# A change to a kernel

A Trainium2 kernel in raw Bass. Each change is traced through the code before it is run; then its result is given, and at the end why.

## The inputs

The reference program's inputs, by name, type and shape:

~~~text
x: float32 [8, 512, 2048]
itok_B_3_7: int32 [8]
L0_cond_weight: float32 [8, 2048, 2048]
L0_ffn_W_res: float32 [16, 2048]
L0_ffn_W_pre: float32 [4, 2048]
L0_ffn_W_post: float32 [4, 2048]
L0_ffn_H_res_base: float32 [4, 4]
L0_ffn_H_pre_base: float32 [4]
L0_ffn_H_post_base: float32 [4]
L0_ffn_gate: float32 [1]
L0_ffn_W_branch: float32 [512, 512]
~~~

## The kernel

This version passes the check below. Parts that the changes do not touch are left out, as marked.

~~~python
from contextlib import ExitStack
import numpy as np
import concourse.bass as bass
from concourse import mybir
F32 = mybir.dt.float32
F32R = mybir.dt.float32r
I32 = mybir.dt.int32
ACT = mybir.ActivationFunctionType
ALU = mybir.AluOpType
AX = mybir.AxisListType.X
P = 128
BATCHES, TOKENS, DIM = 8, 512, 2048
ADAPTERS = 8
STREAMS = 4
C = DIM // STREAMS
TILES = TOKENS // P
CHUNKS = DIM // P
UNIT_CHUNKS = 2
PASS_UNITS = CHUNKS // UNIT_CHUNKS
UNITS = STREAMS * PASS_UNITS
LO_SLOTS = 4
HI_SLOTS = 4
AHEAD = 2
NRES = STREAMS * STREAMS
NLOGIT = NRES + 2 * STREAMS
GATE = NLOGIT
MIX_PAIRS = TILES * 2
OUT_SLOTS = 4
RMS_EPS = 1.1920929e-07
TAU = 0.1
BLOCKS = 2
FAST = 24
FIRST_X = 3
CONSTANTS_AT = 6
WARM_UP = 40
VECTOR_SUBS = (0, 1)
GPSIMD_SUBS = tuple(U for U in range(UNITS) if U not in VECTOR_SUBS)
VS, GS = len(VECTOR_SUBS), len(GPSIMD_SUBS)
TURN_AT = {True: (0, 1, 2, 3), False: (1, 5, 8, 11)}
PROJECT_AT = {True: (1, 2, 3, 4), False: (4, 8, 11, 15)}
SPLIT_AT = {True: (0, 0, 1, 1), False: (1, 3, 4, 6)}
GATHER_AT = 5
RMS_AT = 0
STATS_AT = 3
BLOCK_AT = (3, 12)
FAST_AT = ((5, 12), (13, 20))
FINAL_AT = 20
PRE_AT = (8, 12, 16, 24)
PRE_T_AT = (10, 14, 23, 26)
PRE_SPLIT_AT = (11, 15, 24, 27)
Y_AT = (13, 17, 25, 28)
MIX_AT = (21, 22, 24, 25, 26, 27, 29, 30)
RESIDUAL_AT = (14, 15, 16, 17, 24, 25, 26, 27)
STORE_AT = (23, 24, 26, 27, 28, 29, 31, 31)
DVE_STEPS = 404 + BLOCKS * FAST * 6
ASKS, DONES = 9, 10
END_VECTOR = (((0, 0), (0, 1)), ((1, 0), (1, 1)), ((2, 0), (2, 1)), ((3, 0),))
END_TENSOR = ((0, 2), (1, 2), (2, 2), (3, 1), (3, 2))
END_GPSIMD_TERMS = TILES * STREAMS - 2
PARTS = 2
W_PARTS = X_PARTS = UNIT_CHUNKS * PARTS
ROWMAX, LOG, SUM, COLMAX, A, B, INV = range(7)
def build(nc, xt, xn, wt, ids, wall, base, wb, out):
    ctx = ExitStack()
    with ctx:
        def sb(name, shape, dt=F32):
            return ctx.enter_context(nc.sbuf_tensor(name, shape, dt))
        def ps(name, shape):
            return ctx.enter_context(nc.psum_tensor(name, shape, F32))
        def sem(name):
            return ctx.enter_context(nc.semaphore(name))
        def raw_and_low(name, shape):
            place = nc.sbuf_base
            raw = sb(name + "_raw", shape)
            assert nc.sbuf_base - place == int(np.prod(shape[1:])) * 4
            return raw, nc.alloc_sbuf_tensor_at(name + "_lo", shape, F32R, offset=place)
        x_hi = sb("x_hi", [P, CHUNKS, TOKENS], F32R)
        x_raw, x_lo = raw_and_low("x", [P, CHUNKS, TOKENS])
        w_raw, w_lo = raw_and_low("w", [P, LO_SLOTS, UNIT_CHUNKS, C])
        w_hi = sb("w_hi", [P, HI_SLOTS, UNIT_CHUNKS, C], F32R)
        cond = sb("cond", [P, 2, STREAMS, TILES, C])
        piece = sb("piece", [P, OUT_SLOTS, 2, C])
        cond_t = sb("cond_t", [P, 2, TOKENS], F32R)
        xpre = sb("xpre", [P, C])
# ... lines 85 to 90 left out
        ident = sb("ident", [P, P])
# ... lines 92 to 98 left out
        gate = sb("gate", [P, 3])
        end_out = x_raw
        end_c, end_term = cond[:, 1, :, :, :], cond[:, 0, :, :, :]
        end_diagonal = w_raw[:].rearrange("p s k c -> p (s k) c")
        assert BATCHES % 2 == 0 and CHUNKS == TILES * STREAMS and LO_SLOTS * UNIT_CHUNKS >= len(END_TENSOR)
        acc = [ps(f"acc{t}", [P, C]) for t in range(TILES)]
        logit_ps = ps("logit_ps", [P, C])
        turn_ps = ps("turn_ps", [P, C])
        y_ps = [ps(f"y_ps{i}", [P, C]) for i in range(2)]
        end_bank = acc + [y_ps[0]]
        w_in = [sem(f"w_in{i}") for i in range(LO_SLOTS)]
        x_in = [sem(f"x_in{i}") for i in range(PASS_UNITS)]
        base_in, wall_in, wb_in = sem("base_in"), sem("wall_in"), sem("wb_in")
        const_hi, const_ready = sem("const_hi"), sem("const_ready")
        ident_zero, ident_ready = sem("ident_zero"), sem("ident_ready")
        w_hi_ready = sem("w_hi_ready")
        w_lo_vector, w_lo_gpsimd = sem("w_lo_vector"), sem("w_lo_gpsimd")
        x_hi_ready, x_lo_ready = sem("x_hi_ready"), sem("x_lo_ready")
        unit_done = sem("unit_done")
        acc_done = sem("acc_done")
# ... lines 119 to 136 left out
        mixed = sem("mixed")
        residual_in = [sem(f"residual_in{i}") for i in range(OUT_SLOTS)]
        stored = [sem(f"stored{i}") for i in range(OUT_SLOTS)]
        block = ctx.enter_context(nc.Block())
        def wait_unit(eng, b, unit):
            n, u = divmod(unit, PASS_UNITS)
            if isinstance(b, int) and b * UNITS + unit < 0:
                return
            if u < PASS_UNITS - 1:
                eng.wait_ge(unit_done, (b * STREAMS + n) * (PASS_UNITS - 1) + u + 1)
            else:
                eng.wait_ge(acc_done, (b * STREAMS + n + 1) * TILES)
        def turned_jobs(plan, n, at):
            return [k for k, when in enumerate(plan[n == 0]) if when == at]
        def batches(eng, body, ending):
            for b in range(BATCHES):
                body(b, b % 2, b > 0)
            ending()
        @block.sync
        def _(sp):
            def index(value):
                return value if isinstance(value, int) else sp.snap(value)
            def adapter_of(b):
                return sp.value_load(ids[0:1, bass.ds(b, 1)], min_val=0, max_val=ADAPTERS - 1)
            def load_weights(adapter, b, unit):
                slot = unit % LO_SLOTS
                place = index(adapter * UNITS + unit % UNITS)
                wait_unit(sp, b, unit - LO_SLOTS)
                sp.dma_start(w_raw[:, slot, :, :],
                             wt[bass.ds(place, 1), :, :]
                             .rearrange("a p (k c) -> (a p) k c", k=UNIT_CHUNKS)
                             ).then_inc(w_in[slot], 16)
            def load_x(b, u, pieces_of=None):
                place = index(b * PASS_UNITS + u)
                if pieces_of is not None:
                    count = index(pieces_of * 2 * 16)
                wait_unit(sp, b - 1, 3 * PASS_UNITS + u)
                if pieces_of is not None:
                    for slot in range(OUT_SLOTS):
                        sp.wait_ge(stored[slot], count)
                sp.dma_start(x_raw[:, 2 * u:2 * u + 2, :],
                             xt[bass.ds(place, 1), :, :]
                             .rearrange("a p (k s) -> (a p) k s", k=UNIT_CHUNKS)
                             ).then_inc(x_in[u], 16)
            def load_last_residual(q):
                wait_unit(sp, BATCHES - 1, 3 * PASS_UNITS + q)
                sp.dma_start(end_out[:, 2 * q:2 * q + 2, :], rows(xn, (BATCHES - 1) * MIX_PAIRS + q)
                             ).then_inc(x_in[q], 16)
            def ending():
                load_last_residual(MIX_PAIRS - 1)
                for q in range(MIX_PAIRS):
                    t, p = divmod(q, 2)
                    streams = [(t, 2 * p), (t, 2 * p + 1)]
                    for n, group in enumerate(END_VECTOR):
                        if group[0] in streams:
                            sp.wait_ge(mixed, 1 + (BATCHES - 1) * MIX_PAIRS + n + 1)
                    for n, stream in enumerate(END_TENSOR):
                        if stream in streams:
                            sp.wait_ge(summed_copied, n + 1)
                    if q == MIX_PAIRS - 1:
                        sp.wait_ge(mixed, 1 + (BATCHES - 1) * MIX_PAIRS + len(END_VECTOR) + 1)
                    elif p == 1:
                        sp.wait_ge(terms_added, (t + 1) * STREAMS)
                    sp.dma_start(rows(out, (BATCHES - 1) * MIX_PAIRS + q),
                                 end_out[:, 2 * q:2 * q + 2, :]).then_inc(stored[q % OUT_SLOTS], 16)
            def rows(t, place):
                return t[bass.ds(place, 1), :, :].rearrange("a p (s c) -> (a p) s c", s=2)
            def body(b, parity, end):
                last = isinstance(b, int) and b == BATCHES - 1
                adapter = adapter_of(b)
                if not end:
                    for u in range(PASS_UNITS):
                        load_x(b, u)
                        if u < AHEAD + 2:
                            load_weights(adapter, b, u)
                        if u == 0:
                            sp.dma_start(base_sb[:], base.to_broadcast([P, NLOGIT + 1])
                                         ).then_inc(base_in, 16)
                    sp.dma_start(wall_raw, wall).then_inc(wall_in, 16)
                    sp.dma_start(wb_raw, wb).then_inc(wb_in, 16)
                else:
                    load_x(b, PASS_UNITS - 1)
                for U in range(UNITS):
                    unit = U + AHEAD + 1
                    if unit < UNITS and (end or U > 0):
                        load_weights(adapter, b, unit)
                    if not last:
                        if unit == UNITS - 1:
                            following = adapter_of(b + 1)
                        if unit >= UNITS:
                            load_weights(following, b, unit)
                    for q in range(MIX_PAIRS):
                        slot, use = q % OUT_SLOTS, q // OUT_SLOTS
                        if end and U == STORE_AT[q]:
                            place = index((b - 1) * MIX_PAIRS + q)
                            sp.wait_ge(mixed, 1 + (b - 1) * MIX_PAIRS + q + 1)
                            sp.dma_start(rows(out, place), piece[:, slot, :, :]
                                         ).then_inc(stored[slot], 16)
                        if end and U == RESIDUAL_AT[q]:
                            place = index((b - 1) * MIX_PAIRS + q)
                            if use > 0:
                                sp.wait_ge(stored[slot], ((b - 1) * 2 + 1) * 16)
                            sp.dma_start(piece[:, slot, :, :], rows(xn, place)
                                         ).then_inc(residual_in[slot], 16)
                    if not last and U > 3 * PASS_UNITS:
                        load_x(b + 1, U - 3 * PASS_UNITS - 1,
                               pieces_of=b if end and U == UNITS - 1 else None)
                    if last and U > 3 * PASS_UNITS:
                        load_last_residual(U - 3 * PASS_UNITS - 1)
            batches(sp, body, ending)
            for slot in range(OUT_SLOTS):
                sp.wait_ge(stored[slot], BATCHES * 2 * 16)
        @block.gpsimd
        def _(pool):
            nc.gpsimd.memset(ident[:], 0.0).then_inc(ident_zero, 1)
            pool.wait_ge(ident_zero, 1)
            nc.gpsimd.affine_select(out=ident[:], in_=ident[:], compare_op=ALU.not_equal,
                                    fill=1.0, base=0, pattern=[[-1, P]],
                                    channel_multiplier=1).then_inc(ident_ready, 1)
            def w_low(b, unit):
                pool.wait_ge(w_hi_ready, b * UNITS + unit + 1)
                lo, hi = unit % LO_SLOTS, unit % HI_SLOTS
                for k in range(UNIT_CHUNKS):
                    for part in range(PARTS):
                        cols = slice(part * C // PARTS, (part + 1) * C // PARTS)
                        nc.gpsimd.tensor_tensor(w_lo[:, lo, k, cols], w_raw[:, lo, k, cols],
                                                w_hi[:, hi, k, cols].bitcast(F32), ALU.subtract
                                                ).then_inc(w_lo_gpsimd, 1)
            def x_low(b, u):
                pool.wait_ge(x_hi_ready, b * PASS_UNITS + u + 1)
                for k in range(2 * u, 2 * u + 2):
                    for part in range(PARTS):
                        cols = slice(part * TOKENS // PARTS, (part + 1) * TOKENS // PARTS)
                        nc.gpsimd.tensor_tensor(x_lo[:, k, cols], x_raw[:, k, cols],
                                                x_hi[:, k, cols].bitcast(F32), ALU.subtract
                                                ).then_inc(x_lo_ready, 1)
            def ending():
                first_tile = (BATCHES - 1) * TILES
                def pre_low(t):
                    pool.wait_ge(pre_hi_ready, first_tile + t + 1)
                    pool.wait_ge(pre_copied, t + 1)
                    nc.gpsimd.tensor_tensor(xpre_t[:, 1, :], xpre[:],
                                            xpre_t[:, 0, :].bitcast(F32), ALU.subtract
                                            ).then_inc(pre_lo_ready, 1)
                def add_y(t):
                    for i in range(STREAMS):
                        plane = t * STREAMS + i
                        pool.wait_ge(x_in[plane // 2], (BATCHES + 1) * 16)
                        pool.wait_ge(y_weighed, plane + 1)
                        nc.gpsimd.tensor_tensor(end_out[:, plane, :], end_out[:, plane, :],
                                                end_term[:, i, t, :], ALU.add
                                                ).then_inc(base_added, 1)
                def mix_stream(t):
                    plane = (t + 1) * STREAMS - 1
                    pool.wait_ge(base_added, plane + 1)
                    for j in range(min(STREAMS, END_GPSIMD_TERMS - t * STREAMS)):
                        pool.wait_ge(terms_ready, t * STREAMS + j + 1)
                        if j > 0:
                            pool.wait_ge(terms_added, t * STREAMS + j)
                        nc.gpsimd.tensor_tensor(end_out[:, plane, :], end_out[:, plane, :],
                                                end_term[:, j, t, :], ALU.add
                                                ).then_inc(terms_added, 1)
# ... lines 299 to 305 left out
            def body(b, parity, end):
                last = isinstance(b, int) and b == BATCHES - 1
                for U in range(UNITS):
                    if U + AHEAD in GPSIMD_SUBS:
                        w_low(b, U + AHEAD)
                    if end and U < 2:
                        x_low(b, PASS_UNITS - 2 + U)
                    if U >= 3 * PASS_UNITS + 2 and not last:
                        x_low(b + 1, U - 3 * PASS_UNITS - 2)
            batches(pool, body, ending)
        @block.scalar
        def _(act):
            nc.scalar.preload_act_table_set("natural_log_exp_and_others")
            def w_high(b, unit):
                act.wait_ge(w_in[unit % LO_SLOTS],
                            (b * (UNITS // LO_SLOTS) + unit // LO_SLOTS + 1) * 16)
                wait_unit(act, b, unit - HI_SLOTS)
                nc.scalar.activation(w_hi[:, unit % HI_SLOTS, :, :],
                                     w_raw[:, unit % LO_SLOTS, :, :], ACT.Copy
                                     ).then_inc(w_hi_ready, 1)
            def x_high(b, u):
                act.wait_ge(x_in[u], (b + 1) * 16)
                ks = slice(2 * u, 2 * u + 2)
                nc.scalar.activation(x_hi[:, ks, :], x_raw[:, ks, :], ACT.Copy
                                     ).then_inc(x_hi_ready, 1)
            def evacuate(b, parity, n, t):
# ... lines 332 to 335 left out
                if n == 0 and not (isinstance(b, int) and b < 2):
                    act.wait_ge(mixed, 1 + (b - 1) * MIX_PAIRS)
                nc.scalar.activation(cond[:, parity, n, t, :], acc[t][:], ACT.Copy
                                     ).then_inc(cond_ready, 1)
# ... lines 340 to 342 left out
            def tile_of_previous_pass(b, parity, n, t):
                if n > 0:
                    evacuate(b, parity, n - 1, t)
                else:
                    evacuate(b - 1, 1 - parity, STREAMS - 1, t)
            def ending():
# ... lines 349 to 351 left out
                def weigh(o, i, weight, signal):
                    nc.scalar.activation(o, i, ACT.Copy, scale=weight).then_inc(signal, 1)
                def split_pre(t):
                    act.wait_ge(pre_turned, first_tile + t + 1)
                    if t > 0:
                        act.wait_ge(y_ready, first_tile + t)
                    nc.scalar.activation(xpre_t[:, 0, :], y_ps[t % 2][:], ACT.Copy
                                         ).then_inc(pre_hi_ready, 1)
                    if t > 0:
                        act.wait_ge(pre_lo_ready, first_tile + t)
                    nc.scalar.activation(xpre[:], y_ps[t % 2][:], ACT.Copy
                                         ).then_inc(pre_copied, 1)
                def weigh_streams(t):
                    for j in range(STREAMS):
                        weigh(end_term[:, j, t, :], end_c[:, j, t, :],
                              logit[:, t, NRES + j:NRES + j + 1], pre_weighed)
                def weigh_y(t):
                    act.wait_ge(y_ready, first_tile + t + 1)
                    for i in range(STREAMS):
                        weigh(end_term[:, i, t, :], acc[t][:],
                              logit[:, t, NRES + STREAMS + i:NRES + STREAMS + i + 1], y_weighed)
                def mix_weight(t, i, j):
                    return kern[:, t * NRES + i * STREAMS + j:][:, 0:1]
                def diagonal(n, j):
                    t, i = END_TENSOR[n]
                    weigh(end_diagonal[:, n, j * P:(j + 1) * P], ident[:],
                          mix_weight(t, i, j), diagonal_ready)
                def term(t, j):
                    if j == 0:
                        act.wait_ge(base_added, (t + 1) * STREAMS)
                    weigh(end_term[:, j, t, :], end_c[:, j, t, :], mix_weight(t, 3, j),
                          terms_ready)
                def copy_sum(n):
                    t, i = END_TENSOR[n]
                    act.wait_ge(summed, n + 1)
                    nc.scalar.activation(end_out[:, t * STREAMS + i, :], end_bank[n][:], ACT.Copy
                                         ).then_inc(summed_copied, 1)
                act.wait_ge(acc_done, job + TILES)
                nc.scalar.activation(cond[:, 1, STREAMS - 1, TILES - 1, :], acc[TILES - 1][:],
                                     ACT.Copy).then_inc(cond_ready, 1)
                for k in range(C // P):
                    act.wait_ge(turn_done, job + k + 1)
# ... lines 394 to 428 left out
            def split_turned(job):
                act.wait_ge(turn_done, job + 1)
                if not (isinstance(job, int) and job == 0):
                    act.wait_ge(project_done, job)
                nc.scalar.activation(cond_t[:, 0, :], turn_ps[:], ACT.Copy
                                     ).then_inc(cond_hi_ready, 1)
            def answer(asked, o, i, func, scale=1.0):
                act.wait_ge(act_ask, asked)
                nc.scalar.activation(o, i, func, scale=scale).then_inc(act_done, 1)
            def copy_logits(b):
                act.wait_ge(project_done, b * STREAMS * TILES)
                nc.scalar.activation(xpre[0:2 * NLOGIT, :], logit_ps[0:2 * NLOGIT, :],
                                     ACT.Copy).then_inc(logit_copied, 1)
            def answer_rms(asks, dones):
                answer(asks + 1, vec[:, 1, 0:TILES], vec[:, 0, 0:TILES], ACT.Ln)
                act.wait_ge(act_done, dones + 1)
                nc.scalar.activation(vec[:, 2, 0:TILES], vec[:, 1, 0:TILES], ACT.Exp,
                                     scale=-0.5).then_inc(act_done, 1)
            def answer_softmaxes(asks):
                heads = logit[:, :, NRES:NLOGIT]
                answer(asks + 2, heads, heads, ACT.Exp)
            def answer_log_step(asks, k):
                ask = asks + (3 if k == 0 else 6)
                if k > 0:
                    answer(ask, vec[:, LOG, :], vec[:, SUM, :], ACT.Ln)
                    ask = ask + 1
                answer(ask, work[:], work[:], ACT.Exp)
                answer(ask + 1, vec[:, LOG, :], vec[:, SUM, :], ACT.Ln)
                answer(ask + 2, work[:], work[:], ACT.Exp)
            def body(b, parity, end):
                last = isinstance(b, int) and b == BATCHES - 1
                if not end:
                    for u in range(FIRST_X):
                        x_high(b, u)
                        if u < AHEAD:
                            w_high(b, u)
                asks, dones = (b - 1) * ASKS, (b - 1) * DONES
                for U in range(UNITS):
                    n, u = divmod(U, PASS_UNITS)
                    if u == 0 and (n > 0 or end):
                        tile_of_previous_pass(b, parity, n, TILES - 1)
                    if U + AHEAD < UNITS:
                        w_high(b, U + AHEAD)
                    elif not last:
                        w_high(b + 1, U + AHEAD - UNITS)
                    for k in turned_jobs(SPLIT_AT, n, u):
                        if n > 0 or end:
                            split_turned((b * STREAMS + n - 1) * TILES + k)
                    if end and U == RMS_AT:
                        answer_rms(asks, dones)
                    if end and U == STATS_AT - 1:
                        copy_logits(b)
                    if end and U < 2:
                        x_high(b, PASS_UNITS - 2 + U)
                    if not last and U >= 3 * PASS_UNITS + 2:
                        x_high(b + 1, U - 3 * PASS_UNITS - 2)
                    if not end and U + AHEAD in range(FIRST_X, PASS_UNITS):
                        x_high(b, U + AHEAD)
                    if not end and U == CONSTANTS_AT:
                        act.wait_ge(wall_in, 16)
                        nc.scalar.activation(wall_sb[:, :, 0:NLOGIT], wall_raw, ACT.Copy
                                             ).then_inc(const_hi, 1)
                        act.wait_ge(wb_in, 16)
                        nc.scalar.activation(wb_sb[:, 0, :, :], wb_raw, ACT.Copy
                                             ).then_inc(const_hi, 1)
                        act.wait_ge(base_in, 16)
                        nc.scalar.activation(gate[:, 0:1], base_sb[:, GATE:GATE + 1], ACT.Exp,
                                             scale=-1.0).then_inc(gate_exp, 1)
                    if end and U == STATS_AT:
                        answer_softmaxes(asks)
                    if end and U in BLOCK_AT:
                        answer_log_step(asks, BLOCK_AT.index(U))
                    for t in range(TILES):
                        if end and U == PRE_SPLIT_AT[t]:
                            act.wait_ge(pre_turned, (b - 1) * TILES + t + 1)
                            if t > 0:
                                act.wait_ge(y_ready, (b - 1) * TILES + t)
                            nc.scalar.activation(xpre_t[:, 0, :], y_ps[t % 2][:], ACT.Copy
                                                 ).then_inc(pre_hi_ready, 1)
                    if u == PASS_UNITS - 1:
                        for t in range(TILES - 1):
                            evacuate(b, parity, n, t)
            batches(act, body, ending)
        @block.vector
        def _(dve):
            def w_low(b, unit):
                dve.wait_ge(w_hi_ready, b * UNITS + unit + 1)
                lo, hi = unit % LO_SLOTS, unit % HI_SLOTS
                nc.vector.tensor_tensor(w_lo[:, lo, :, :], w_raw[:, lo, :, :],
                                        w_hi[:, hi, :, :].bitcast(F32), ALU.subtract
                                        ).then_inc(w_lo_vector, 1)
            def x_low(b, u):
                dve.wait_ge(x_hi_ready, b * PASS_UNITS + u + 1)
                ks = slice(2 * u, 2 * u + 2)
                nc.vector.tensor_tensor(x_lo[:, ks, :], x_raw[:, ks, :],
                                        x_hi[:, ks, :].bitcast(F32), ALU.subtract
                                        ).then_inc(x_lo_ready, X_PARTS)
            def constants():
                dve.wait_ge(const_hi, 2)
                nc.vector.tensor_tensor(wall_sb[:, :, NLOGIT:2 * NLOGIT], wall_raw,
                                        wall_sb[:, :, 0:NLOGIT].bitcast(F32), ALU.subtract
                                        ).then_inc(const_ready, 1)
                nc.vector.tensor_tensor(wb_sb[:, 1, :, :], wb_raw,
                                        wb_sb[:, 0, :, :].bitcast(F32), ALU.subtract
                                        ).then_inc(const_ready, 1)
                dve.wait_ge(ident_ready, 1)
                nc.vector.tensor_tensor(pair_sum[:], ident[0:2 * NLOGIT, 0:NLOGIT],
                                        ident[0:2 * NLOGIT, NLOGIT:2 * NLOGIT], ALU.add
# ... lines 537 to 546 left out
            def turned_low(job):
                dve.wait_ge(cond_hi_ready, job + 1)
                nc.vector.tensor_tensor(cond_t[:, 1, :], turn_ps[:],
                                        cond_t[:, 0, :].bitcast(F32), ALU.subtract
                                        ).then_inc(cond_lo_ready, 1)
            def body(b, parity, end, alone=False):
# ... lines 553 to 556 left out
                def mark(ins):
                    ins.then_inc(step, 1)
                    count[0] += 1
                    return count[0]
                def after(number):
                    dve.wait_ge(step, c * DVE_STEPS + number)
                def link(ins):
                    after(mark(ins))
                asked = [0, 0]
                def ask(ins, dones=1):
                    ins.then_inc(act_ask, 1)
                    asked[1] += dones
                    dve.wait_ge(act_done, c * DONES + asked[1])
# ... lines 570 to 579 left out
                def small(k):
                    return vec[:, k, :].rearrange("p (t i) -> p t i", i=STREAMS)
                def over_rows(k):
                    return small(k).unsqueeze(3).to_broadcast([P, TILES, STREAMS, STREAMS])
                def over_columns(k):
                    return small(k).unsqueeze(2).to_broadcast([P, TILES, STREAMS, STREAMS])
                def mean_square():
                    dve.wait_ge(acc_free, b * STREAMS * TILES)
                    link(reduce(vec[:, 0, 0:TILES], ssq[:], AX, ALU.add))
                    nc.vector.tensor_scalar(vec[:, 0, 0:TILES], vec[:, 0, 0:TILES], 1.0 / DIM,
                                            RMS_EPS, ALU.mult, ALU.add).then_inc(act_ask, 1)
                    asked[1] += 2
# ... lines 592 to 612 left out
                def softmaxes():
                    dve.wait_ge(act_done, c * DONES + asked[1] - 1)
                    link(reduce(head, heads, AX, ALU.add))
                    link(nc.vector.reciprocal(vec[:, A, 0:2 * TILES], vec[:, A, 0:2 * TILES]))
                    link(tt(heads, heads, head_b, ALU.mult))
# ... lines 618 to 671 left out
                def pre(t):
                    if t > 0:
                        dve.wait_ge(pre_turned, c * TILES + t)
                    for j in range(STREAMS):
                        weight = logit[:, t, NRES + j:NRES + j + 1]
# ... lines 677 to 687 left out
                def pre_low(t):
                    dve.wait_ge(pre_hi_ready, c * TILES + t + 1)
                    nc.vector.tensor_tensor(xpre_t[:, 1, :], y_ps[t % 2][:],
                                            xpre_t[:, 0, :].bitcast(F32), ALU.subtract
                                            ).then_inc(pre_lo_ready, 1)
                def mix(t, p):
                    q = 2 * t + p
                    slot = q % OUT_SLOTS
                    dve.wait_ge(residual_in[slot], (c * 2 + q // OUT_SLOTS + 1) * 16)
                    written = [0, 0]
                    for j in range(STREAMS + 1):
                        for s in range(2):
                            i = 2 * p + s
                            if j < STREAMS:
                                source = cond[:, 1 - parity, j, t, :]
                                weight = kern[:, t * NRES + i * STREAMS + j:][:, 0:1]
                            else:
                                source = y_ps[t % 2][:]
                                weight = logit[:, t, NRES + STREAMS + i:][:, 0:1]
                                if s == 0:
                                    dve.wait_ge(y_ready, c * TILES + t + 1)
                            if j > 0:
                                after(written[s])
                            ins = nc.vector.scalar_tensor_tensor(
                                out=piece[:, slot, s, :], in0=source, scalar=weight,
                                in1=piece[:, slot, s, :], op0=ALU.mult, op1=ALU.add)
                            if j == STREAMS and s == 1:
                                ins.then_inc(mixed, 1)
                            else:
                                written[s] = mark(ins)
                def share_ending():
# ... lines 719 to 732 left out
                    def add_term(t, i, j):
                        plane = end_out[:, t * STREAMS + i, :]
                        return nc.vector.scalar_tensor_tensor(
                            out=plane, in0=end_c[:, j, t, :],
                            scalar=kern[:, t * NRES + i * STREAMS + j:][:, 0:1],
                            in1=plane, op0=ALU.mult, op1=ALU.add)
                    for group in END_VECTOR:
                        dve.wait_ge(base_added, max(t * STREAMS + i for t, i in group) + 1)
                        written = {}
                        for j in range(STREAMS):
                            for stream in group:
# ... lines 744 to 748 left out
                                else:
                                    written[stream] = mark(ins)
                    dve.wait_ge(terms_added, END_GPSIMD_TERMS)
                    for k in range(END_GPSIMD_TERMS, TILES * STREAMS):
                        ins = add_term(TILES - 1, STREAMS - 1, k % STREAMS)
                        if k < TILES * STREAMS - 1:
                            link(ins)
                        else:
                            ins.then_inc(mixed, 1)
                if alone:
                    share_ending()
# ... lines 760 to 764 left out
                            w_low(b, u)
                for U in range(UNITS):
                    n, u = divmod(U, PASS_UNITS)
                    if U + AHEAD in VECTOR_SUBS:
                        w_low(b, U + AHEAD)
                    if not last and U + AHEAD >= UNITS:
                        w_low(b + 1, U + AHEAD - UNITS)
                    if first and U + AHEAD in range(FIRST_X, PASS_UNITS):
                        x_low(b, U + AHEAD)
                    if first and U == CONSTANTS_AT:
# ... lines 775 to 806 left out
        def _(pe):
            def half_unit(b, U, half):
                n, u = divmod(U, PASS_UNITS)
                if half:
                    pass
                elif U in VECTOR_SUBS:
                    pe.wait_ge(w_lo_vector, b * VS + VECTOR_SUBS.index(U) + 1)
                else:
                    pe.wait_ge(w_lo_gpsimd, (b * GS + GPSIMD_SUBS.index(U) + 1) * W_PARTS)
                if n == 0 and not half:
                    pe.wait_ge(x_lo_ready, (b * PASS_UNITS + u + 1) * X_PARTS)
                for t in range(half * TILES // 2, (half + 1) * TILES // 2):
                    if u == 0 and not (n == 0 and isinstance(b, int) and b == 0):
                        pe.wait_ge(acc_free, (b * STREAMS + n - 1) * TILES + t + 1)
                    rows = slice(t * P, (t + 1) * P)
                    for k in range(UNIT_CHUNKS):
# ... lines 823 to 833 left out
            def turn(source, plane_job, k):
                if k == 0:
                    pe.wait_ge(cond_ready, plane_job + TILES)
                if not (isinstance(plane_job, int) and plane_job + k == 0):
                    pe.wait_ge(cond_lo_ready, plane_job + k)
                for t in range(TILES):
                    mm = nc.tensor.transpose(turn_ps[:, t * P:(t + 1) * P],
                                             source[:, t, k * P:(k + 1) * P], ident[:])
                mm.then_inc(turn_done, 1)
            def project(n, k, job, parts=cond_t):
                pe.wait_ge(cond_lo_ready, job + 1)
                chunk = n * (C // P) + k
                nc.tensor.matmul(logit_ps[0:2 * NLOGIT, :], wall_sb[:, chunk, :],
                                 parts[:, 0, :], start=(chunk == 0), stop=False,
                                 skip_group_check=True)
                mm = nc.tensor.matmul(logit_ps[0:NLOGIT, :], wall_sb[:, chunk, 0:NLOGIT],
                                      parts[:, 1, :], start=False, stop=(chunk == CHUNKS - 1),
                                      skip_group_check=True)
                mm.then_inc(project_done, 1)
            def gather(b):
                pe.wait_ge(logit_copied, b)
                for t in range(TILES):
                    mm = nc.tensor.matmul(turn_ps[:, t * NLOGIT:(t + 1) * NLOGIT],
                                          xpre[0:2 * NLOGIT, t * P:(t + 1) * P], pair_sum[:],
                                          start=True, stop=True)
                mm.then_inc(logit_gathered, 1)
            def turn_pre(c, t):
                tile = c * TILES + t
                pe.wait_ge(pre_ready, tile + 1)
                pe.wait_ge(mixed, 1 + c * MIX_PAIRS + max(0, t - 1) * 2)
                for k in range(C // P):
                    cols = slice(k * P, (k + 1) * P)
                    mm = nc.tensor.transpose(y_ps[t % 2][:, cols], xpre[:, cols], ident[:])
                mm.then_inc(pre_turned, 1)
            def branch(c, t, bank):
                pe.wait_ge(pre_lo_ready, c * TILES + t + 1)
                for k in range(C // P):
                    cols = slice(k * P, (k + 1) * P)
                    high, low = xpre_t[:, 0, cols], xpre_t[:, 1, cols]
                    for m, (stationary, half) in enumerate(((high, 0), (high, 1), (low, 0))):
                        mm = nc.tensor.matmul(bank[:], stationary, wb_sb[:, half, k, :],
                                              start=(k == 0 and m == 0),
                                              stop=(k == C // P - 1 and m == 2))
                mm.then_inc(y_ready, 1)
            def ending():
# ... lines 879 to 909 left out
                gather(BATCHES)
                pe.wait_ge(acc_free, BATCHES * STREAMS * TILES)
                turn_terms(0)
                for t in range(TILES):
# ... lines 914 to 916 left out
                for n, (t, i) in enumerate(END_TENSOR):
                    pe.wait_ge(base_added, (t + 1) * STREAMS)
                    nc.tensor.matmul(end_bank[n][:], ident[:], end_out[:, t * STREAMS + i, :],
                                     start=True, stop=False)
                for n, (t, i) in enumerate(END_TENSOR):
                    for j in range(STREAMS):
                        pe.wait_ge(diagonal_ready, n * STREAMS + j + 1)
                        mm = nc.tensor.matmul(end_bank[n][:],
                                              end_diagonal[:, n, j * P:(j + 1) * P],
                                              end_c[:, j, t, :], start=False,
                                              stop=(j == STREAMS - 1))
                    mm.then_inc(summed, 1)
            def body(b, parity, end):
                for H in range(2 * UNITS):
                    U, half = divmod(H, 2)
                    n = U // PASS_UNITS
                    half_unit(b, U, half)
                    if n > 0 or end:
                        job = (b * STREAMS + n - 1) * TILES
                        plane, side = (n - 1, parity) if n > 0 else (STREAMS - 1, 1 - parity)
                        at = H % (2 * PASS_UNITS)
                        for k in turned_jobs(PROJECT_AT, n, at):
                            project(plane, k, job + k)
                        for k in turned_jobs(TURN_AT, n, at):
                            if n == 1 and k == 0 and not end:
                                pe.wait_ge(const_ready, 3)
                            if n == 1 and k == 0 and end:
                                pe.wait_ge(stats_read, b)
                            turn(cond[:, side, plane, :, :], job, k)
                    if end and H == GATHER_AT:
                        gather(b)
                    for t in range(TILES):
                        if end and half and U == PRE_T_AT[t]:
                            turn_pre(b - 1, t)
                        if end and half and U == Y_AT[t]:
                            branch(b - 1, t, y_ps[t % 2])
# ... lines 953 to 956 left out
def kernel(x, itok_B_3_7, L0_cond_weight, L0_ffn_W_res, L0_ffn_W_pre, L0_ffn_W_post,
# ... lines 958 to 980 left out
    args = [nc.dram_tensor(name, a.shape, mybir.dt.from_np(a.dtype), kind="ExternalInput").ap()
            for name, a in arrays.items()]
    out = nc.dram_tensor("out", (BATCHES * MIX_PAIRS, P, 2 * C), F32, kind="ExternalOutput").ap()
# ... lines 984 to 988 left out
~~~

## The check

Each version is built for the chip and then run in the instruction-level simulator with its race detector on. The run must end, and the outputs must be finite and agree with the reference within bounds. A version can fail by a data race, a semaphore race, a deadlock, NaN or inf, wrong values, a read of memory that it has not written, or a refusal by the build. The simulator fills memory that was never written with NaN and refuses most reads of bytes that still belong to an earlier tile.

## Change 1, to the kernel above

~~~diff
--- before.py
+++ after.py
@@ -25,7 +25,7 @@
 NLOGIT = NRES + 2 * STREAMS
 GATE = NLOGIT
 MIX_PAIRS = TILES * 2
-OUT_SLOTS = 4
+OUT_SLOTS = 3
 RMS_EPS = 1.1920929e-07
 TAU = 0.1
 BLOCKS = 2
@@ -33,9 +33,7 @@
 FIRST_X = 3
 CONSTANTS_AT = 6
 WARM_UP = 40
-VECTOR_SUBS = (0, 1)
-GPSIMD_SUBS = tuple(U for U in range(UNITS) if U not in VECTOR_SUBS)
-VS, GS = len(VECTOR_SUBS), len(GPSIMD_SUBS)
+VECTOR_SUBS = 2
 TURN_AT = {True: (0, 1, 2, 3), False: (1, 5, 8, 11)}
 PROJECT_AT = {True: (1, 2, 3, 4), False: (4, 8, 11, 15)}
 SPLIT_AT = {True: (0, 0, 1, 1), False: (1, 3, 4, 6)}
@@ -50,7 +48,7 @@
 PRE_SPLIT_AT = (11, 15, 24, 27)
 Y_AT = (13, 17, 25, 28)
 MIX_AT = (21, 22, 24, 25, 26, 27, 29, 30)
-RESIDUAL_AT = (14, 15, 16, 17, 24, 25, 26, 27)
+RESIDUAL_AT = (14, 15, 16, 24, 25, 26, 28, 29)
 STORE_AT = (23, 24, 26, 27, 28, 29, 31, 31)
 DVE_STEPS = 404 + BLOCKS * FAST * 6
 ASKS, DONES = 9, 10
@@ -58,7 +56,7 @@
 END_TENSOR = ((0, 2), (1, 2), (2, 2), (3, 1), (3, 2))
 END_GPSIMD_TERMS = TILES * STREAMS - 2
 PARTS = 2
-W_PARTS = X_PARTS = UNIT_CHUNKS * PARTS
+X_PARTS = UNIT_CHUNKS * PARTS
 ROWMAX, LOG, SUM, COLMAX, A, B, INV = range(7)
 def build(nc, xt, xn, wt, ids, wall, base, wb, out):
     ctx = ExitStack()
@@ -78,6 +76,7 @@
         x_raw, x_lo = raw_and_low("x", [P, CHUNKS, TOKENS])
         w_raw, w_lo = raw_and_low("w", [P, LO_SLOTS, UNIT_CHUNKS, C])
         w_hi = sb("w_hi", [P, HI_SLOTS, UNIT_CHUNKS, C], F32R)
+        w_neg = sb("w_neg", [P, UNIT_CHUNKS, C])
         cond = sb("cond", [P, 2, STREAMS, TILES, C])
         piece = sb("piece", [P, OUT_SLOTS, 2, C])
         cond_t = sb("cond_t", [P, 2, TOKENS], F32R)
@@ -112,7 +111,8 @@
         const_hi, const_ready = sem("const_hi"), sem("const_ready")
         ident_zero, ident_ready = sem("ident_zero"), sem("ident_ready")
         w_hi_ready = sem("w_hi_ready")
-        w_lo_vector, w_lo_gpsimd = sem("w_lo_vector"), sem("w_lo_gpsimd")
+        w_lo_vector, w_neg_ready = sem("w_lo_vector"), sem("w_neg_ready")
+        w_lo_in = [sem(f"w_lo_in{i}") for i in range(LO_SLOTS)]
         x_hi_ready, x_lo_ready = sem("x_hi_ready"), sem("x_lo_ready")
         unit_done = sem("unit_done")
         acc_done = sem("acc_done")
@@ -137,6 +137,7 @@
         mixed = sem("mixed")
         residual_in = [sem(f"residual_in{i}") for i in range(OUT_SLOTS)]
         stored = [sem(f"stored{i}") for i in range(OUT_SLOTS)]
+        end_stored = sem("end_stored")
         block = ctx.enter_context(nc.Block())
         def wait_unit(eng, b, unit):
             n, u = divmod(unit, PASS_UNITS)
@@ -146,6 +147,10 @@
                 eng.wait_ge(unit_done, (b * STREAMS + n) * (PASS_UNITS - 1) + u + 1)
             else:
                 eng.wait_ge(acc_done, (b * STREAMS + n + 1) * TILES)
+        def low_landed(eng, number):
+            slot, before = number % LO_SLOTS, sum(k % LO_SLOTS == number % LO_SLOTS
+                                                  for k in range(VECTOR_SUBS))
+            eng.wait_ge(w_lo_in[slot], (number // LO_SLOTS + 1 - before) * 16)
         def turned_jobs(plan, n, at):
             return [k for k, when in enumerate(plan[n == 0]) if when == at]
         def batches(eng, body, ending):
@@ -166,14 +171,9 @@
                              wt[bass.ds(place, 1), :, :]
                              .rearrange("a p (k c) -> (a p) k c", k=UNIT_CHUNKS)
                              ).then_inc(w_in[slot], 16)
-            def load_x(b, u, pieces_of=None):
+            def load_x(b, u):
                 place = index(b * PASS_UNITS + u)
-                if pieces_of is not None:
-                    count = index(pieces_of * 2 * 16)
                 wait_unit(sp, b - 1, 3 * PASS_UNITS + u)
-                if pieces_of is not None:
-                    for slot in range(OUT_SLOTS):
-                        sp.wait_ge(stored[slot], count)
                 sp.dma_start(x_raw[:, 2 * u:2 * u + 2, :],
                              xt[bass.ds(place, 1), :, :]
                              .rearrange("a p (k s) -> (a p) k s", k=UNIT_CHUNKS)
@@ -198,7 +198,7 @@
                     elif p == 1:
                         sp.wait_ge(terms_added, (t + 1) * STREAMS)
                     sp.dma_start(rows(out, (BATCHES - 1) * MIX_PAIRS + q),
-                                 end_out[:, 2 * q:2 * q + 2, :]).then_inc(stored[q % OUT_SLOTS], 16)
+                                 end_out[:, 2 * q:2 * q + 2, :]).then_inc(end_stored, 16)
             def rows(t, place):
                 return t[bass.ds(place, 1), :, :].rearrange("a p (s c) -> (a p) s c", s=2)
             def body(b, parity, end):
@@ -226,26 +226,26 @@
                         if unit >= UNITS:
                             load_weights(following, b, unit)
                     for q in range(MIX_PAIRS):
-                        slot, use = q % OUT_SLOTS, q // OUT_SLOTS
+                        place = (b - 1) * MIX_PAIRS + q
+                        slot, use = place % OUT_SLOTS, place // OUT_SLOTS
                         if end and U == STORE_AT[q]:
-                            place = index((b - 1) * MIX_PAIRS + q)
-                            sp.wait_ge(mixed, 1 + (b - 1) * MIX_PAIRS + q + 1)
+                            sp.wait_ge(mixed, 1 + place + 1)
                             sp.dma_start(rows(out, place), piece[:, slot, :, :]
                                          ).then_inc(stored[slot], 16)
                         if end and U == RESIDUAL_AT[q]:
-                            place = index((b - 1) * MIX_PAIRS + q)
                             if use > 0:
-                                sp.wait_ge(stored[slot], ((b - 1) * 2 + 1) * 16)
+                                sp.wait_ge(stored[slot], use * 16)
                             sp.dma_start(piece[:, slot, :, :], rows(xn, place)
                                          ).then_inc(residual_in[slot], 16)
                     if not last and U > 3 * PASS_UNITS:
-                        load_x(b + 1, U - 3 * PASS_UNITS - 1,
-                               pieces_of=b if end and U == UNITS - 1 else None)
+                        load_x(b + 1, U - 3 * PASS_UNITS - 1)
                     if last and U > 3 * PASS_UNITS:
                         load_last_residual(U - 3 * PASS_UNITS - 1)
             batches(sp, body, ending)
+            pairs = (BATCHES - 1) * MIX_PAIRS
             for slot in range(OUT_SLOTS):
-                sp.wait_ge(stored[slot], BATCHES * 2 * 16)
+                sp.wait_ge(stored[slot], len(range(slot, pairs, OUT_SLOTS)) * 16)
+            sp.wait_ge(end_stored, MIX_PAIRS * 16)
         @block.gpsimd
         def _(pool):
             nc.gpsimd.memset(ident[:], 0.0).then_inc(ident_zero, 1)
@@ -254,14 +254,10 @@
                                     fill=1.0, base=0, pattern=[[-1, P]],
                                     channel_multiplier=1).then_inc(ident_ready, 1)
             def w_low(b, unit):
-                pool.wait_ge(w_hi_ready, b * UNITS + unit + 1)
-                lo, hi = unit % LO_SLOTS, unit % HI_SLOTS
-                for k in range(UNIT_CHUNKS):
-                    for part in range(PARTS):
-                        cols = slice(part * C // PARTS, (part + 1) * C // PARTS)
-                        nc.gpsimd.tensor_tensor(w_lo[:, lo, k, cols], w_raw[:, lo, k, cols],
-                                                w_hi[:, hi, k, cols].bitcast(F32), ALU.subtract
-                                                ).then_inc(w_lo_gpsimd, 1)
+                pool.wait_ge(w_neg_ready, b * UNITS + unit - VECTOR_SUBS + 1)
+                lo = unit % LO_SLOTS
+                nc.gpsimd.dma_start(w_raw[:, lo, :, :], w_neg[:], accum_op=ALU.add
+                                    ).then_inc(w_lo_in[lo], 16)
             def x_low(b, u):
                 pool.wait_ge(x_hi_ready, b * PASS_UNITS + u + 1)
                 for k in range(2 * u, 2 * u + 2):
@@ -306,7 +302,7 @@
             def body(b, parity, end):
                 last = isinstance(b, int) and b == BATCHES - 1
                 for U in range(UNITS):
-                    if U + AHEAD in GPSIMD_SUBS:
+                    if b * UNITS + U + AHEAD < BATCHES * UNITS:
                         w_low(b, U + AHEAD)
                     if end and U < 2:
                         x_low(b, PASS_UNITS - 2 + U)
@@ -323,6 +319,14 @@
                 nc.scalar.activation(w_hi[:, unit % HI_SLOTS, :, :],
                                      w_raw[:, unit % LO_SLOTS, :, :], ACT.Copy
                                      ).then_inc(w_hi_ready, 1)
+                number = b * UNITS + unit
+                if number < VECTOR_SUBS:
+                    return
+                act.wait_ge(w_hi_ready, number + 1)
+                if number > VECTOR_SUBS:
+                    low_landed(act, number - 1)
+                nc.scalar.activation(w_neg[:], w_hi[:, unit % HI_SLOTS, :, :].bitcast(F32),
+                                     ACT.Copy, scale=-1.0).then_inc(w_neg_ready, 1)
             def x_high(b, u):
                 act.wait_ge(x_in[u], (b + 1) * 16)
                 ks = slice(2 * u, 2 * u + 2)
@@ -691,9 +695,9 @@
                                             xpre_t[:, 0, :].bitcast(F32), ALU.subtract
                                             ).then_inc(pre_lo_ready, 1)
                 def mix(t, p):
-                    q = 2 * t + p
-                    slot = q % OUT_SLOTS
-                    dve.wait_ge(residual_in[slot], (c * 2 + q // OUT_SLOTS + 1) * 16)
+                    place = c * MIX_PAIRS + 2 * t + p
+                    slot = place % OUT_SLOTS
+                    dve.wait_ge(residual_in[slot], (place // OUT_SLOTS + 1) * 16)
                     written = [0, 0]
                     for j in range(STREAMS + 1):
                         for s in range(2):
@@ -765,10 +769,6 @@
                             w_low(b, u)
                 for U in range(UNITS):
                     n, u = divmod(U, PASS_UNITS)
-                    if U + AHEAD in VECTOR_SUBS:
-                        w_low(b, U + AHEAD)
-                    if not last and U + AHEAD >= UNITS:
-                        w_low(b + 1, U + AHEAD - UNITS)
                     if first and U + AHEAD in range(FIRST_X, PASS_UNITS):
                         x_low(b, U + AHEAD)
                     if first and U == CONSTANTS_AT:
@@ -809,10 +809,10 @@
                 n, u = divmod(U, PASS_UNITS)
                 if half:
                     pass
-                elif U in VECTOR_SUBS:
-                    pe.wait_ge(w_lo_vector, b * VS + VECTOR_SUBS.index(U) + 1)
+                elif b * UNITS + U < VECTOR_SUBS:
+                    pe.wait_ge(w_lo_vector, U + 1)
                 else:
-                    pe.wait_ge(w_lo_gpsimd, (b * GS + GPSIMD_SUBS.index(U) + 1) * W_PARTS)
+                    low_landed(pe, b * UNITS + U)
                 if n == 0 and not half:
                     pe.wait_ge(x_lo_ready, (b * PASS_UNITS + u + 1) * X_PARTS)
                 for t in range(half * TILES // 2, (half + 1) * TILES // 2):
~~~

### Trace

1. Hunks in order.
- `OUT_SLOTS` 4 to 3: `piece`, `residual_in`, `stored`.
- `VECTOR_SUBS` becomes the integer 2; `GPSIMD_SUBS`, `VS`, `GS` go.
- `RESIDUAL_AT` retimed.
- `W_PARTS` goes.
- New buffer `w_neg` [P, 2, 512] fp32.
- `w_lo_gpsimd` replaced by `w_neg_ready` and `w_lo_in[0..3]`.
- New semaphore `end_stored`.
- New `low_landed`: a wait on `w_lo_in[slot]`.
- `load_x` loses the `stored` waits.
- Ending stores increment `end_stored`.
- SP body: slot and use from global `place`; final waits recounted.
- Pool `w_low`: accumulating DMA `w_neg` into `w_raw[:, lo]`.
- Pool loop condition covers every unit from 2 on.
- ACT `w_high`: adds the negated copy into `w_neg`.
- DVE `mix`: slot from `place`.
- DVE loop: both `w_low` calls removed.
- PE `half_unit`: waits on `w_lo_vector` or `low_landed`.

2. Space. `piece` is 3·2·512·4 = 12288 B, down from 16384. `w_neg` is 2·512·4 = 4096 B. Net change is zero. Semaphores: minus 1, plus 1+4, plus 1, minus 2; small against 256.

3. Counts on `w_lo_in`. `before` is 1 for slots 0 and 1, and 0 for slots 2 and 3. Pool issues `w_low(b, U+2)` for global numbers 2 to 255 (b=7: 224+U+2 < 256 gives U ≤ 29).
- Number 2: slot 2, (0+1−0)·16 = 16, first DMA on slot 2.
- Number 4: slot 0, (1+1−1)·16 = 16, first on slot 0.
- Number 33: slot 1, (8+1−1)·16 = 128; DMAs 5, 9, ..., 33 are eight.
- Number 255: slot 3, 64·16; DMAs 3, ..., 255 are 64.
For unit 32 or 33 of batch b, `unit % LO_SLOTS` equals the global slot, since 32 is a multiple of 4. The counts agree.

4. Can two DMAs share one `w_lo_in` in flight? The negation of number n waits `low_landed(act, number - 1)`, and the DMA of n waits `w_neg_ready` ≥ n−1, the count reached by that negation (number 2 gives 1). The DMAs therefore run one at a time. ACT calls `w_high` for numbers 0, 1, then 2..255 in order, so `w_neg_ready` ends at 254, matching pool's last wait 255−2+1.

5. `w_neg`. Written by ACT after `act.wait_ge(w_hi_ready, number + 1)`, which closes the same-engine read of `w_hi`. Overwrite of `w_neg` waits on the previous DMA's full 16. The DMA read waits `w_neg_ready`. Every byte is written before the first read.

6. `w_raw[:, lo]` as accumulate target. Its load is behind `act.wait_ge(w_in[...])`, then the high copy, then `w_hi_ready`, then the negation, then the DMA: ordered by completed increments. The next load into the slot waits `wait_unit(sp, b, unit - LO_SLOTS)`; PE finishes that unit only after `low_landed(pe, ...)`. In the ending, `end_diagonal` writes come after ACT's wait on `acc_done`, behind PE's wait for number 255 (if the partly printed order holds). The Trainium skill, "DMA: Bandwidth & Descriptors", puts accumulating DMAs on GpSimd only; this one is issued there, fp32 to fp32, no cast. The DMA itself is legal and ordered.

7. Deadlock among ACT, pool and PE? ACT at U negates U+2 after DMA U+1 lands. Pool issues DMA U+1 at U−1, then `x_low` waits `x_hi_ready` from ACT's `x_high` at the same U−1, which ACT reaches after that negation. PE's unit U needs DMA U, issued at pool step U−2. `wait_unit(act, b, unit - 4)` looks back only. No cycle appears.

8. `piece` slots. Batch 1 (place = q), SP order by U:
- U14–16: residuals 0, 1, 2 into slots 0, 1, 2, use 0.
- U23: store 0. U24: store 1; residual 3 (slot 0, use 1) waits `stored[0]` ≥ 16, store 0.
- U25: residual 4 (slot 1) waits store 1.
- U26: q=2 store comes first in the q loop; residual 5 (slot 2) waits store 2.
- U27: store 3. U28: store 4; residual 6 (slot 0, use 2) waits 32: stores 0, 3.
- U29: store 5; residual 7 (slot 1, use 2) waits stores 1, 4. U31: stores 6, 7.
Residual q is issued by U no later than `MIX_AT[q]` (24/25, 25/26, 26/27, 28/29, 29/30), and each store waited on is issued earlier on SP. Batch 2: place 8 is slot 2, use 2, waits stores 2, 5; place 9 slot 0, use 3, stores 0, 3, 6. DVE waits (place//3+1)·16, the count of loads into that slot. Each store on a slot follows its mix, which follows its residual, which follows the previous store, so one DMA per semaphore is in flight.

9. Final waits. 56 pairs: slots get 19, 19, 18 stores; `len(range(slot, 56, 3))` gives the same. `end_stored` is waited once at 128, the full total of eight DMAs. The removed `pieces_of` waits ordered `stored` before the first residuals of the next batch, which had no wait at use 0; `use * 16` now covers this for every place ≥ 3.

10. DVE. `w_low(b, u)` at the partly printed prologue remains; whether it covers exactly units 0 and 1 of batch 0 is in left-out lines, as is any use of `VECTOR_SUBS` as a tuple. PE waits 1 and 2 on `w_lo_vector`, consistent with two calls. `DVE_STEPS` is untouched, since `w_low` never increments `step`.

11. Who writes the bytes that PE reads as the low weight? The matmul lines of `half_unit` are left out and the diff does not touch them. `w_lo` is the only float32r tensor holding the low part, and before the change every low part was written through `w_lo[:, lo, ...]`. `raw_and_low` makes `w_lo` a separate tensor, `alloc_sbuf_tensor_at(name + "_lo", shape, F32R, offset=place)`, over the bytes of `w_raw`.
- Numbers 0, 1: DVE writes `w_lo[:, 0]`, `w_lo[:, 1]`; PE reads after.
- Number 2: SP writes `w_raw[:, 2]`, the DMA accumulates into `w_raw[:, 2]`. No instruction ever writes `w_lo[:, 2]` or `w_lo[:, 3]`.
- Number 4: SP reloads `w_raw[:, 0]`; the last write is under `w_raw`.
The values there are right (raw − hi). The name is not: a read through `w_lo[:, 2]` finds bytes last written as `w_raw`. The check refuses most reads of bytes that belong to another tile. This happens at batch 0, unit 2, on every schedule.

12. Build side of the same point. The float32r operand is now produced by an fp32 DMA rather than an engine write that rounds to float32r. The DMA page notes a float32r destination always casts; the destination here is named `w_raw`, so no cast occurs. Whether the build refuses an unrounded float32r matmul operand, the Trainium skill does not say. Numerically the residue is small, so wrong values are unlikely.

13. Weighing. Semaphore counts, slot reuse and issue order close in steps 3 to 9. The one open fault is step 11: PE's low-weight read of slot 2 through `w_lo`, never written under that name, certain and early. A build refusal over the float32r operand would come earlier but rests on unknown behaviour, so it ranks second. The forecast is a refused read of memory belonging to another tensor at unit 2 of batch 0.

Verdict before the run: it reads memory that it has not written, or goes out of bounds (chance of passing: 22 in 100).

### Result

The version read memory that it had not written, or went out of bounds.

~~~text
RuntimeError: Attempt to read data for sbuf tensor w_lo_50 (id: 10) accessed memory that's potentially conflicting with
  - w_raw (line 65, 
~~~

## Trying a fix

Step 11 found this fault. The message's w_lo_50 (id: 10) is the alias w_lo that the matmul likely reads. Its bytes are still owned by w_raw from line 65, the target of both the load and the accumulate. The message is cut after that line number.

~~~diff
--- before.py
+++ after.py
@@ -114,4 +114,5 @@
         w_lo_vector, w_neg_ready = sem("w_lo_vector"), sem("w_neg_ready")
         w_lo_in = [sem(f"w_lo_in{i}") for i in range(LO_SLOTS)]
+        w_lo_ready = sem("w_lo_ready")
         x_hi_ready, x_lo_ready = sem("x_hi_ready"), sem("x_lo_ready")
         unit_done = sem("unit_done")
@@ -257,6 +258,8 @@
                 pool.wait_ge(w_neg_ready, b * UNITS + unit - VECTOR_SUBS + 1)
                 lo = unit % LO_SLOTS
-                nc.gpsimd.dma_start(w_raw[:, lo, :, :], w_neg[:], accum_op=ALU.add
+                nc.gpsimd.dma_start(w_neg[:], w_raw[:, lo, :, :], accum_op=ALU.add
                                     ).then_inc(w_lo_in[lo], 16)
+                low_landed(pool, b * UNITS + unit)
+                nc.gpsimd.tensor_copy(w_lo[:, lo, :, :], w_neg[:]).then_inc(w_lo_ready, 1)
             def x_low(b, u):
                 pool.wait_ge(x_hi_ready, b * PASS_UNITS + u + 1)
@@ -325,5 +328,5 @@
                 act.wait_ge(w_hi_ready, number + 1)
                 if number > VECTOR_SUBS:
-                    low_landed(act, number - 1)
+                    act.wait_ge(w_lo_ready, number - VECTOR_SUBS)
                 nc.scalar.activation(w_neg[:], w_hi[:, unit % HI_SLOTS, :, :].bitcast(F32),
                                      ACT.Copy, scale=-1.0).then_inc(w_neg_ready, 1)
@@ -813,5 +816,5 @@
                     pe.wait_ge(w_lo_vector, U + 1)
                 else:
-                    low_landed(pe, b * UNITS + U)
+                    pe.wait_ge(w_lo_ready, b * UNITS + U - VECTOR_SUBS + 1)
                 if n == 0 and not half:
                     pe.wait_ge(x_lo_ready, (b * PASS_UNITS + u + 1) * X_PARTS)
~~~

The DMA now adds w_raw into w_neg, and a GpSimd copy writes the sum under the name w_lo as float32r, before PE reads it. ACT reuses w_neg only after that copy. The counts run 1 to 254 for numbers 2 to 255, and no SBUF is added. The remaining risks are a fault hidden behind the first, such as the accumulating DMA's treatment or the retimed piece slots, and GpSimd's added wait before x_low. Chance of passing: 77 in 100.

The patched version passed the check.

The pass confirms step 11's name clash and finds no second fault; the patched version was not run on a chip. The patch ends the refusal, since GpSimd now writes `w_lo` after the DMA. By the printed code it mends no missing order that a chip would meet: it adds a write under the name that the check asks for. That PE is the reader remains a guess at left-out matmul lines. The patch gives up part of the change: GpSimd computes again for each such unit and waits for its DMA before `x_low`.

## Why change 1 failed

The rule comes from the message and the check: most reads through one tensor's name are refused while those bytes were last written under another's. `raw_and_low` lays `w_lo` over the bytes of `w_raw`. In the kernel before the change, every load into `w_raw` was followed by a `tensor_tensor` writing `w_lo[:, lo, ...]`, which put the bytes under `w_lo` before PE read them.

By the code, only the checker objects to the name: the bytes are written and `low_landed(pe, ...)` orders the read (chip not run).

The trace in hindsight. Step 11 decided it. It had to infer PE's read of `w_lo`, because the matmul lines of `half_unit` are left out; the message confirms the tensor pair, not unit 2 or slot 2. Step 10 rested on the left-out prologue and step 6 on the partly printed ending. The first result settles step 12's doubt over a build refusal, since the build accepted the operand, and step 10's doubt over a tuple use of `VECTOR_SUBS` at build. The patched version ran to the end with the retimed slots and final waits of steps 8 and 9 unchanged. It keeps the one-at-a-time order of step 4, but through `w_lo_ready` in place of ACT's `low_landed`.

To carry over. When two tensor names share the same SBUF bytes and a change replaces the instruction that produces the data, check that the last write before each read is made under the name the reader uses, because this check refuses most reads otherwise, even where the bytes and the order are right.
